# A change to a kernel

A Trainium2 kernel in Tile. Each change is traced through the code before it is run; then its result is given, and at the end why.

## The inputs

The reference program's inputs, by name, type and shape:

~~~text
x: float32 [1, 4096, 512]
ctx_1024: float32 [1, 3202, 512]
itok_BxS2_4_31999: int32 [1, 3202]
ctxb_2048x64: float32 [1, 3202, 64]
L0_xattn_A: float32 [64, 64]
L0_xattn_Bmat: float32 [512, 64]
L0_xattn_Cmat: float32 [64, 512]
L0_xattn_W_in: float32 [512, 512]
L0_xattn_b_in: float32 [512]
L0_xattn_W_qkv: float32 [1536, 512]
L0_xattn_b_qkv: float32 [1536]
L0_xattn_W_o: float32 [512, 512]
L0_xattn_b_o: float32 [512]
L0_xattn_W_prog: float32 [512, 64]
L0_xattn_b_prog: float32 [512]
L0_xattn_g1: float32 [512]
L0_xattn_beta1: float32 [512]
L0_xattn_g2: float32 [512]
L0_xattn_beta2: float32 [512]
~~~

## The kernel

This version passes the check below. Parts that the changes do not touch are left out, as marked.

~~~python
from contextlib import ExitStack
import concourse.bass as bass
import concourse.tile as tile
from concourse import mybir
from concourse.masks import make_identity
from concourse._compat import with_exitstack
F32 = mybir.dt.float32
BF16 = mybir.dt.bfloat16
I32 = mybir.dt.int32
AF = mybir.ActivationFunctionType
ALU = mybir.AluOpType
AX = mybir.AxisListType
PSUM = bass.MemoryType.PSUM
DRAM = bass.MemoryType.DRAM
T, S2, H, NH, HD, NS = 4096, 3202, 512, 8, 64, 64
P = 128
NC = H // P
NCH = 26
CK = 124
NDC = NCH // 2
GC = 4
QB = 512
NQB = T // QB
NT = QB // P
QU = QB // 2
LAG = 3
EPS = 1e-5
L = 16
WARM = 8
NCK = T // L // 2
TOL = 2.0**-21
def keys(c):
    return CK if c < GC else CK - 1
def key0(c):
    return c * (CK - 1) + min(c, GC)
# ... lines 36 to 58 left out
):
    nc = tc.nc
    dram = ctx.enter_context(tc.tile_pool(name="dram", bufs=1, space=DRAM))
    x1d = dram.tile([T, H], F32, name="x1d")
    kd = dram.tile([NC, NDC, P, 2 * CK], F32, name="kd")
    vd = dram.tile([NC, NDC, CK, 2, P], F32, name="vd")
    const = ctx.enter_context(tc.tile_pool(name="const", bufs=1))
    u = const.tile([P, L, NCK], F32, name="u")
    ident = const.tile([P, P], F32, name="ident")
    make_identity(nc, ident)
    ones = const.tile([P, HD], F32, name="ones")
    nc.vector.memset(ones, 1.0)
    neg_half = const.tile([P, 1], F32, name="neg_half")
    nc.gpsimd.memset(neg_half, -0.5)
    g1s = const.tile([P, NC], F32, name="g1s")
    be1s = const.tile([P, NC], F32, name="be1s")
    g2s = const.tile([P, NC], F32, name="g2s")
    be2s = const.tile([P, NC], F32, name="be2s")
    bqkv = const.tile([P, 3 * NC], F32, name="bqkv")
    wc = const.tile([P, NC, NS], F32, name="wc")
    bu = const.tile([P, 1], F32, name="bu")
    rowb = const.tile([P, H], F32, name="rowb")
    modb = const.tile([P, H], F32, name="modb")
    a_t = const.tile([P, P], F32, name="a_t")
    nc.vector.memset(a_t, 0.0)
    actx = ctx.enter_context(ExitStack())
    kv = actx.enter_context(tc.tile_pool(name="kv", bufs=1))
    wq = kv.tile([P, NC, H], F32, name="wq")
    wo = kv.tile([P, NC, H], F32, name="wo")
    ln = actx.enter_context(tc.tile_pool(name="ln", bufs=2))
    def normalize(xt, n, name, later=False, pool=None):
        pool = pool or ln
        st = pool.tile([P, nc.vector.BN_STATS_DIM], F32, tag="st", name=f"st_{name}")
        nc.vector.bn_stats(st[:n], xt[:n])
        mv = pool.tile([P, nc.vector.BN_AGGR_DIM], F32, tag="mv", name=f"mv_{name}")
        nc.vector.bn_aggr(mv[:n], st[:n])
        ve = pool.tile([P, 1], F32, tag="ve", name=f"ve_{name}")
        nc.gpsimd.tensor_scalar(ve[:n], mv[:n, 1:2], EPS, None, ALU.add)
        rstd = pool.tile([P, 1], F32, tag="rstd", name=f"rstd_{name}")
        nc.gpsimd.tensor_tensor(rstd[:n], ve[:n], neg_half[:n], ALU.pow)
        nmr = pool.tile([P, 1], F32, tag="nmr", name=f"nmr_{name}")
        nc.gpsimd.tensor_scalar(
            nmr[:n], mv[:n, 0:1], rstd[:n], -1.0, ALU.mult, ALU.mult
        )
        def scaled():
            xh = pool.tile([P, H], F32, tag="xh", name=f"xh_{name}")
            nc.scalar.activation(
                xh[:n], xt[:n], AF.Identity, bias=nmr[:n], scale=rstd[:n]
            )
            return xh
        return scaled if later else scaled()
    def transposes(pool, tag, xh, n, name):
        tp = pool.tile([P, NC, P], F32, tag=tag, name=f"tp_{name}")
        for c in range(NC):
            nc.tensor.transpose(
                tp[:, c, :n], xh[:n, c * P : (c + 1) * P], ident[:n, :n]
            )
        return tp[:, :, :n]
    xp_ = actx.enter_context(tc.tile_pool(name="xp", bufs=2))
    xnp = actx.enter_context(tc.tile_pool(name="xnp", bufs=2))
    qp = actx.enter_context(tc.tile_pool(name="qp", bufs=6))
    ps_m = actx.enter_context(tc.tile_pool(name="ps_m", bufs=2, space=PSUM))
    qt = {}
    def queries(Q, fetched=None):
        xns = []
        for half in range(2):
            xn = xnp.tile([P, NC, QU], F32, tag="xn", name=f"xn_{Q}_{half}")
            xns.append(xn)
            for t in range(NT // 2):
                r = Q * QB + half * QU + t * P
                if fetched:
                    xt = fetched[:, half * (NT // 2) + t, :]
                else:
                    xt = xp_.tile([P, H], F32, tag="x", name=f"x_{r}", bufs=3)
                    nc.sync.dma_start(xt, x[r : r + P, :])
                    yield False
                scaled = normalize(xt, P, f"x{r}", later=True)
                yield False
                yield False
                xh = scaled()
                yield False
                tp = transposes(ps_m, "m", xh, P, f"x{r}")
                yield True
                nc.scalar.copy(xn[:, :, t * P : (t + 1) * P], tp)
                yield False
                yield False
        for hp in range(NC):
            pq = ps_m.tile([P, 512], F32, tag="m", name=f"pq_{Q}_{hp}")
            for half in range(2):
                for i in range(NC):
                    nc.tensor.matmul(
                        pq[:, half * QU : (half + 1) * QU],
                        wq[:, i, hp * P : (hp + 1) * P],
                        xns[half][:, i, :],
                        start=(i == 0),
                        stop=(i == NC - 1),
                    )
            yield True
            t = qp.tile([P, QB], F32, tag="q", name=f"q_{Q}_{hp}")
            nc.scalar.activation(
                t, pq, AF.Identity, bias=bias[:, hp : hp + 1], scale=HD**-0.5
            )
            qt[Q, hp] = t
            yield False
    prep = ExitStack()
    kps = prep.enter_context(tc.tile_pool(name="kps", bufs=2, space=PSUM))
    wp = prep.enter_context(tc.tile_pool(name="wkv", bufs=1))
    cin = prep.enter_context(tc.tile_pool(name="cin", bufs=3))
    ctp = prep.enter_context(tc.tile_pool(name="cT", bufs=2))
    wsrc = wqkv_t.rearrange("(c p) o -> p c o", p=P)
    bias = const.tile([P, 3 * NC], F32, name="bias")
    wk = wp.tile([P, NC, H], F32, name="wk")
    wv = wp.tile([P, NC, H], F32, name="wv")
    raw = [wp.tile([P, NC, H], F32, name=f"raw_{k}") for k in "qkv"]
    def fetch_w(k, queue, part=slice(0, NC)):
        queue.dma_start(raw[k][:, part], wsrc[:, part, k * H : (k + 1) * H])
    def gain(k, w):
        for i in range(NC):
            nc.vector.tensor_scalar(
                w[:, i, :], raw[k][:, i, :], g1s[:, i : i + 1], None, ALU.mult
            )
    def shift(k):
        pr = ps_m.tile([P, 512], F32, tag="m", name=f"pr_{k}")
        for i in range(NC):
            nc.tensor.matmul(
                pr[0:1, :], be1s[:, i : i + 1], raw[k][:, i, :],
                start=(i == 0), stop=(i == NC - 1),
            )
        yield
        row = wp.tile([1, H], F32, name=f"shift_{k}")
        nc.vector.tensor_copy(row, pr[0:1, :])
        yield
        pb = ps_m.tile([P, 512], F32, tag="m", name=f"pb_{k}")
        for o in range(NC):
            nc.tensor.matmul(
                pb[:, o : o + 1], row[:, o * P : (o + 1) * P], ones[0:1, 0:1],
                start=True, stop=True,
            )
        yield
        nc.vector.tensor_tensor(
            bias[:, k * NC : (k + 1) * NC],
            pb[:, :NC],
            bqkv[:, k * NC : (k + 1) * NC],
            ALU.add,
        )
        yield
    def side():
        fetch_w(0, nc.scalar)
        yield from shift(2)
        win = wp.tile([P, NC, H], F32, name="win")
        nc.scalar.dma_start(win, w_in.rearrange("(c p) i -> p c i", p=P))
        bm = wp.tile([P, NC, NS], F32, name="bm")
        nc.scalar.dma_start(bm, bmat.rearrange("(c p) s -> p c s", p=P))
        bi = wp.tile([P, NC], F32, name="bi")
# ... lines 213 to 215 left out
        cb = wp.tile([P, S2 // P, NS], F32, name="cb")
        a = S2 // P * P
        nc.scalar.dma_start(cb, ctxb[:a, :].rearrange("(p c) d -> p c d", p=P))
        cb2 = wp.tile([S2 - a, NS], F32, name="cb2")
        nc.scalar.dma_start(cb2, ctxb[a:, :])
        x0 = wp.tile([P, NT, H], F32, name="x0")
# ... lines 222 to 225 left out
        wp_t = wp.tile([NS, H], F32, name="wp_t")
        nc.scalar.dma_start(wp_t, wprog_t)
        for k in (0, NS):
            nc.scalar.dma_start(a_t[k : k + NS, k : k + NS], at)
        yield
        nc.scalar.dma_start(wo, wo_t.rearrange("(c p) o -> p c o", p=P))
        pw = ps_m.tile([P, 512], F32, tag="m", name="pw")
        for c in range(NC):
            nc.tensor.matmul(
                pw[:NS, :], bm[:, c, :], win[:, c, :], start=(c == 0), stop=(c == NC - 1)
            )
        yield
        wct = wp.tile([NS, H], F32, name="wct")
        nc.vector.tensor_copy(wct, pw[:NS, :])
        yield
        pt = ps_m.tile([P, NC, P], F32, tag="m", name="pt")
        for i in range(NC):
            nc.tensor.transpose(
                pt[:, i, :NS], wct[:, i * P : (i + 1) * P], ident[:NS, :NS]
            )
        yield
        wcr = wp.tile([P, NC, NS], F32, name="wcr")
# ... lines 248 to 253 left out
        pb = ps_m.tile([P, 512], F32, tag="m", name="pb")
        for c in range(NC):
            nc.tensor.matmul(
                pb[:NS, 0:1], bm[:, c, :], bi[:, c : c + 1], start=(c == 0), stop=False
            )
# ... lines 259 to 265 left out
        sums = wp.tile([P, NS], F32, name="sums")
        nc.vector.tensor_reduce(sums, cb.rearrange("p c d -> p d c"), AX.X, ALU.add)
        nc.scalar.dma_start(x0, x[:QB, :].rearrange("(t p) h -> p t h", p=P))
        yield
        pm = ps_m.tile([P, 512], F32, tag="m", name="pm")
        for i, t in enumerate((sums, cb2)):
            n = t.shape[0]
            nc.tensor.matmul(
                pm[:NS, 0:1], t, ones[:n, 0:1], start=(i == 0), stop=(i == 1)
            )
        yield
        mean = wp.tile([NS, 1], F32, name="mean")
        nc.vector.tensor_scalar(mean, pm[:NS, 0:1], 1.0 / S2, None, ALU.mult)
        yield
        for dst, terms in (
            (modb, [(mean, wp_t)]),
            (rowb, [(bias[:, 2 * NC + c : 2 * NC + c + 1], wo[:, c, :]) for c in range(NC)]),
        ):
            pr = ps_m.tile([P, 512], F32, tag="m", name="pr")
            for i, (left, right) in enumerate(terms):
                nc.tensor.matmul(
                    pr, left.to_broadcast([left.shape[0], P]), right,
                    start=(i == 0), stop=(i == len(terms) - 1),
# ... lines 289 to 294 left out
    def load_chunk(c):
        if c < NCH:
            n = keys(c)
            xt = cin.tile([CK, H], F32, tag="cx", name=f"cx_{c}", bufs=8)
            nc.sync.dma_start(xt[:n], ctx_in[key0(c) : key0(c) + n, :])
            cxs[c] = xt
    def norm_chunk(c):
        if c < NCH:
            xhs[c] = normalize(cxs.pop(c), keys(c), f"c{c}", pool=cin)
    def turn_chunk(c):
        if c < NCH:
            g, n = c // GC, keys(c)
            if c % GC == 0:
                cts[g] = ctp.tile([P, NC, GC * CK], F32, tag="ct", name=f"ct_{g}")
            o = key0(c) - key0(g * GC)
            copy = nc.vector.tensor_copy if c % 2 else nc.scalar.copy
            copy(cts[g][:, :, o : o + n], transposes(kps, "t", xhs.pop(c), n, f"c{c}"))
    with tc.manual_schedule():
# ... lines 313 to 331 left out
        first = shift(1)
        for c in range(NCH):
# ... lines 334 to 337 left out
            pv = kps.tile([P, 512], F32, tag="v", name=f"pv_{c}")
# ... lines 339 to 347 left out
            vs = cin.tile([CK, NC, P], F32, tag="vs", name=f"vs_{c}")
# ... lines 349 to 362 left out
            for hp in range(NC):
                pk = kps.tile([P, 512], F32, tag="k", name=f"pk_{g}_{hp}")
# ... lines 365 to 372 left out
                ks = cin.tile([P, GC * CK], F32, tag="ks", name=f"ks_{g}_{hp}")
# ... lines 374 to 384 left out
    lctx = ExitStack()
    ps_s = lctx.enter_context(tc.tile_pool(name="ps_s", bufs=2, space=PSUM))
    ps_b = lctx.enter_context(tc.tile_pool(name="ps_b", bufs=1, space=PSUM))
    ps_o = lctx.enter_context(tc.tile_pool(name="ps_o", bufs=1, space=PSUM))
    accp = actx.enter_context(tc.tile_pool(name="accp", bufs=2))
    op = actx.enter_context(tc.tile_pool(name="op", bufs=6))
    small = actx.enter_context(tc.tile_pool(name="small", bufs=2))
    kp = lctx.enter_context(tc.tile_pool(name="kp", bufs=NDC))
    sp_ = lctx.enter_context(tc.tile_pool(name="sp_", bufs=NDC + LAG + 4))
    o_t = {}
    def scores(w, c):
        n, q = keys(2 * c), w["q"]
        s = ps_s.tile([P, 2, 2, QU], F32, tag="s", name=f"s_{w['name']}_{c}")
        for b in range(2):
            for a in range(2):
                r = slice(a * HD, (a + 1) * HD)
                nc.tensor.matmul(
                    s[:n, a, b, :],
                    kts[(*w["at"][:2], c)][r, b * n : (b + 1) * n],
                    q[r],
                    start=True,
                    stop=True,
                )
        t = sp_.tile([CK, 2, 2, QU], F32, tag="s", name=f"p_{w['name']}_{c}")
        w["s"][c] = t
        w["ps"] = s
        nc.scalar.copy(t[:n], s[:n])
    def running(w, c):
        n, s = keys(2 * c), w["ps"]
        if c == 0:
            w["top"] = w["s"][0]
            return
        before = w["top"]
        if c == 1:
            w["top"] = accp.tile([CK, 2, 2, QU], F32, tag="top", name=f"top_{w['name']}")
        nc.vector.tensor_tensor(w["top"][:n], s[:n], before[:n], ALU.max)
    def maximum(w):
        m = small.tile([P, 2, 2], F32, tag="m", name=f"m_{w['name']}")
        tps = []
        for t in range(2):
            tp = ps_m.tile([P, 2, 2, CK], F32, tag="m", name=f"tt_{w['name']}_{t}")
            tps.append(tp)
            for a in range(2):
                for b in range(2):
                    nc.tensor.transpose(
                        tp[:, a, b, :],
                        w["top"][:, a, b, t * P : (t + 1) * P],
                        ident[:CK, :CK],
                    )
        yield
        for t in range(2):
            nc.vector.tensor_reduce(
                m[:, t, :], tps[t].rearrange("p a b k -> p a (b k)"), AX.X, ALU.max
            )
        yield
        mb = ps_b.tile([P, 2, QU], F32, tag="b", name=f"mb_{w['name']}")
        w["mb"] = mb
        for t in range(2):
            for a in range(2):
                nc.tensor.transpose(
                    mb[:CK, a, t * P : (t + 1) * P],
                    m[:, t, a : a + 1].to_broadcast([P, CK]),
                    ident,
                )
    def subtract(w, c):
        n, t = keys(2 * c), w["s"][c]
        nc.vector.tensor_tensor(
            t[:n],
            t[:n],
            w["mb"][:n].unsqueeze(2).to_broadcast([n, 2, 2, QU]),
            ALU.subtract,
        )
    def weights(w, c):
        n, t = keys(2 * c), w["s"][c]
        nc.scalar.activation(t[:n], t[:n], AF.Exp)
        if w["last"] and c in PE_SUMS:
            return
        before = w.get("acc")
        if before is None:
            w["acc"] = t
            return
        if c == 1:
            w["acc"] = accp.tile([CK, 2, 2, QU], F32, tag="acc", name=f"acc_{w['name']}")
        nc.gpsimd.tensor_tensor(w["acc"][:n], t[:n], before[:n], ALU.add)
    def product(w, c):
        n, t = keys(2 * c), w["s"].pop(c)
        if c == 0:
            w["po"] = ps_o.tile([P, 2, QU], F32, tag="o", name=f"po_{w['name']}")
        for b in range(2):
            for a in range(2):
                nc.tensor.matmul(
                    w["po"][a * HD : (a + 1) * HD, 0, :],
                    vts[(*w["at"][:2], c)][:n, b, a * HD : (a + 1) * HD],
                    t[:n, a, b, :],
                    start=(c == 0 and b == 0),
                    stop=(c == NDC - 1 and b == 1),
                )
        if w["last"] and c in PE_SUMS:
            if c == PE_SUMS[0]:
                w["pd"] = ps_m.tile([P, 512], F32, tag="m", name=f"pd_{w['name']}")
            sums(w["pd"], t, n, c == PE_SUMS[0], False)
    def sums(pd, t, n, start, stop):
        for b in range(2):
            for a in range(2):
                nc.tensor.matmul(
                    pd[a * HD : (a + 1) * HD, :QU],
                    ones[:n],
                    t[:n, a, b, :],
                    start=(start and b == 0),
                    stop=(stop and b == 1),
                )
    def finish_last(w):
        Q, hp, half = w["at"]
        o = o_t[Q, hp][:, half * QU : (half + 1) * QU]
        nc.scalar.copy(o, w["po"][:, 0, :])
        sums(w["pd"], w["acc"], CK, False, True)
        rd = op.tile([P, QU], F32, tag="rd", name="rd_last", bufs=1)
        for t in range(2):
            nc.vector.reciprocal(
                rd[:, t * P : (t + 1) * P], w["pd"][:, t * P : (t + 1) * P]
            )
        nc.vector.tensor_tensor(o, o, rd, ALU.mult)
    def finish(w):
        Q, hp, half = w["at"]
        name = w["name"]
        if half == 0:
            o_t[Q, hp] = op.tile([P, QB], F32, tag="o", name=f"o_{Q}_{hp}")
        o = o_t[Q, hp][:, half * QU : (half + 1) * QU]
        nc.scalar.copy(o, w["po"][:, 0, :])
        acc = w["acc"]
        both = accp.tile([CK, 2, QU], F32, tag="both", name=f"both_{name}", bufs=1)
        nc.gpsimd.tensor_tensor(both, acc[:, :, 0, :], acc[:, :, 1, :], ALU.add)
        yield False
        yield False
        pd = ps_m.tile([P, 2, 2, CK], F32, tag="m", name=f"pd_{name}")
        for t in range(2):
            for a in range(2):
                nc.tensor.transpose(
                    pd[:, t, a, :], both[:, a, t * P : (t + 1) * P], ident[:CK, :CK]
                )
        yield True
        rd = small.tile([P, 2, 2], F32, tag="rd", name=f"rd_{name}")
        nc.vector.tensor_reduce(rd, pd, AX.X, ALU.add)
        nc.vector.reciprocal(rd, rd)
        wide = op.tile([P, 2, 2, HD], F32, tag="rd", name=f"wide_{name}", bufs=1)
        nc.scalar.copy(wide, rd.unsqueeze(3).to_broadcast([P, 2, 2, HD]))
        yield False
        yield False
        rb = ps_m.tile([P, 512], F32, tag="m", name=f"rb_{name}")
        for t in range(2):
            nc.tensor.transpose(
                rb[:, t * P : (t + 1) * P],
                wide[:, t].rearrange("p a d -> p (a d)"),
                ident,
            )
        yield True
        nc.vector.tensor_tensor(o, o, rb[:, :QU], ALU.mult)
        yield False
    def project(Q, tiles=range(NT), pools=None):
        xp, n_x, n_t = pools or (xp_, 3, 1)
        for t in tiles:
            r = Q * QB + t * P
            xt = xp.tile([P, H], F32, tag="x", name=f"xr_{r}", bufs=n_x)
            nc.sync.dma_start(xt, x[r : r + P, :])
            yield False
            nc.gpsimd.tensor_tensor(xt, xt, rowb, ALU.add)
            pa = ps_m.tile([P, H], F32, tag="m", name=f"pa_{r}")
            for c in range(NC):
                nc.tensor.matmul(
                    pa,
                    o_t[Q, c][:, t * P : (t + 1) * P],
                    wo[:, c, :],
                    start=(c == 0),
                    stop=(c == NC - 1),
                )
            yield True
            x1 = xp.tile([P, H], F32, tag="x1", name=f"x1_{r}")
            nc.vector.tensor_tensor(x1, pa, xt, ALU.add)
            scaled = normalize(x1, P, f"y{r}", later=True)
            xs = x1
            if Q == NQB - 1:
                nc.gpsimd.tensor_tensor(xt, x1, modb, ALU.add)
                xs = xt
            yield False
            yield False
            yield False
            xh = scaled()
            yield False
            nc.sync.dma_start(x1d[r : r + P, :], xs)
            tp = transposes(ps_m, "m", xh, P, f"y{r}")
            yield True
            xn = xp.tile([P, NC, P], F32, tag="xn2", name=f"xn2_{r}", bufs=n_t)
            nc.scalar.copy(xn, tp)
            yield False
            yield False
            half, c0 = divmod(r // L, NCK)
            hs = slice(half * NS, (half + 1) * NS)
            pu = ps_m.tile([P, P], F32, tag="m", name=f"pu_{r}")
            for c in range(NC):
                nc.tensor.matmul(
                    pu[hs], wc[:, c, :], xn[:, c, :], start=(c == 0), stop=(c == NC - 1)
                )
            yield True
            nc.vector.tensor_scalar(
                u[hs, :, c0 : c0 + P // L].rearrange("s j c -> s c j"),
                pu[hs].rearrange("s (c j) -> s c j", j=L),
                bu[hs],
                None,
                ALU.add,
            )
            yield False
    kts, vts = {}, {}
    def load_k(i, c):
        Q, hp, half = units[i]
        if half == 0:
            t = kp.tile([P, 2 * CK], F32, tag="k", name=f"k_{Q}_{hp}_{c}")
            n = 2 * keys(2 * c)
            nc.sync.dma_start(t[:, :n], kd[hp, c, :, :n])
            kts[Q, hp, c] = t
    def load_v(i, c):
        Q, hp, half = units[i]
        if half == 0:
            t = kp.tile([CK, 2, P], F32, tag="v", name=f"v_{Q}_{hp}_{c}")
            n = keys(2 * c)
            nc.sync.dma_start(t[:n], vd[hp, c, :n])
            vts[Q, hp, c] = t
    units = [(Q, hp, half) for Q in range(NQB) for hp in range(NC) for half in range(2)]
    steps = [(i, c) for i in range(len(units)) for c in range(NDC)]
    AHEAD = 4
    PE_SUMS = range(2, NDC, 2)
    ws, first, rest = {}, [], []
    held = {}
    def at(k):
        if 0 <= k < len(steps):
            return ws[steps[k][0]], steps[k][1]
    def background(more=True):
        for k, g in enumerate((first, rest)):
            for again in range(2):
                if not g or not (more or held.get(k)):
                    break
                was = held.get(k)
                held[k] = next(g[0], None)
                if held[k] is None:
                    g.pop(0)
                    continue
                if not was:
                    break
    with tc.manual_schedule():
        for g in range(AHEAD):
            load_k(*steps[g])
        for g in range(len(steps) + NDC + LAG + 2):
# ... lines 636 to 640 left out
            if g < len(steps):
                i, c = steps[g]
                Q, hp, half = units[i]
                if c == 0:
                    ws[i] = dict(
                        name=f"{Q}_{hp}_{half}", at=units[i], s={}, last=i == len(units) - 1,
                        q=qt[Q, hp][:, half * QU : (half + 1) * QU],
                    )
                    if (hp, half) == (1, 1) and Q + 1 < NQB:
                        rest.append(queries(Q + 1))
            now, prev, sub, exp, mul = at(g), at(g - 1), at(b), at(b - 1), at(b - 2)
            ends = {k: at(g - k)[0] for k in (1, 2, 3) if at(g - k) and at(g - k)[1] == NDC - 1}
            if 3 in ends and sub:
                subtract(*sub)
            if prev:
                running(*prev)
            if exp:
                weights(*exp)
            if now:
                scores(*now)
            if 3 not in ends and sub:
                subtract(*sub)
            if 2 in ends:
                next(ends[2]["max"])
            if mul:
                product(*mul)
                if mul[0]["last"] and mul[1] == NDC - 1:
                    finish_last(mul[0])
                elif mul[1] == NDC - 1:
                    first.append(finish(mul[0]))
                    if mul[0]["at"][1:] == (NC - 1, 1):
                        rest.insert(0, project(mul[0]["at"][0]))
            if 3 in ends:
                next(ends[3]["max"], None)
            background(more=1 not in ends)
            if 1 in ends:
                ends[1]["max"] = maximum(ends[1])
                next(ends[1]["max"])
        while first or rest:
            background()
    lctx.close()
    tp_ = ctx.enter_context(tc.tile_pool(name="tp_", bufs=1))
    x1r = x1d.rearrange("(v c j) o -> v j c o", v=2, j=L)
# ... lines 684 to 686 left out
    def fetch(v, j, c0, c1, name):
        if (v, j) not in rows or c0 == 0:
            rows[v, j] = tp_.tile([P, H], F32, tag="row", name=f"row_{name}_{v}_{j}", bufs=2 * L)
        t = rows[v, j][c0:c1]
        nc.sync.dma_start(t, x1r[v, j, c0:c1])
        if c0 == 0:
            nc.gpsimd.tensor_tensor(t, t, modb[:c1], ALU.add)
    tails = [project(NQB - 1, (t,), (tp_, NT, NT)) for t in range(NT)]
    for g in tails:
        next(g)
    for j in range(L):
        fetch(0, j, 0, NCK, "c")
        fetch(1, j, 0, done, "c")
    while tails:
        for g in list(tails):
            if next(g, None) is None:
                tails.remove(g)
    for j in range(L):
        fetch(1, j, done, NCK, "c")
    sp = tp_
    c2 = sp.tile([P, H], F32, name="c2")
    for k in (0, NS):
        nc.scalar.dma_start(c2[k : k + NS], cmat)
    a_half = sp.tile([P, P], F32, name="a_half")
    nc.vector.tensor_scalar(a_half, a_t, 0.5, None, ALU.mult)
    thp = ctx.enter_context(tc.tile_pool(name="thp", bufs=2))
    ps_z = ctx.enter_context(tc.tile_pool(name="ps_z", bufs=3, space=PSUM))
    ps_y = ctx.enter_context(tc.tile_pool(name="ps_y", bufs=3, space=PSUM))
    us = sp.tile([P, NCK], F32, name="us")
# ... lines 716 to 718 left out
    he = [sp.tile([P, NCK], F32, name=f"he{i}") for i in range(2)]
    h = sp.tile([P, L, NCK], F32, name="h")
    ok = sp.tile([P, NCK], F32, name="ok")
    def move(dst, t):
        nc.vector.tensor_copy(dst[:, 1:], t[:, : NCK - 1])
        nc.vector.tensor_copy(dst[NS:, 0:1], t[:NS, NCK - 1 :])
    def sweep(first, start, name, each=None):
        banks = {}
        for j in range(first, L):
            q = j // 4
            if q not in banks:
                z = ps_z.tile([P, 4, NCK], F32, tag="z", name=f"z_{name}_{q}")
# ... lines 731 to 747 left out
            th = thp.tile([P, NCK], F32, tag="th", name=f"th_{name}_{j}")
# ... lines 749 to 752 left out
    def output(j, name):
        s = thp.tile([P, NCK], F32, tag="st", name=f"st_{name}_{j}")
        nc.vector.scalar_tensor_tensor(s, h[:, j, :], 0.5, u[:, j, :], ALU.mult, ALU.add)
        pys = []
        for v in range(2):
            r = slice(v * NS, (v + 1) * NS)
            py = ps_y.tile([P, H], F32, tag="y", name=f"py_{name}_{j}_{v}")
            pys.append(py)
            nc.tensor.matmul(py, s[r], c2[r], start=True, stop=True)
        for v, py in enumerate(pys):
# ... lines 763 to 772 left out
    top = sp.tile([P, 1], F32, name="top")
# ... lines 774 to 777 left out
    df = sp.tile([P, NCK], F32, name="df")
# ... lines 779 to 784 left out
    bad = sp.tile([P, 1], F32, name="bad")
    nc.vector.tensor_reduce(bad, ok, AX.X, ALU.add, negate=True)
    nc.vector.tensor_scalar(bad, bad, float(NCK), None, ALU.add)
    pbad = ps_y.tile([P, H], F32, tag="y", name="pbad")
    nc.tensor.matmul(pbad[0:1, 0:1], bad, ones[:, 0:1], start=True, stop=True)
    nbad = sp.tile([1, 1], I32, name="nbad")
# ... lines 791 to 801 left out
def _columns(a):
    return a.reshape(-1, P).T
_L = "L0_xattn_"
_INS = [
# ... lines 806 to 824 left out
def kernel(**inputs):
# ... lines 826 to 832 left out
    for name, lay in _INS:
# ... lines 834 to 836 left out
        args.append(
            nc.dram_tensor(
# ... lines 839 to 841 left out
    args.append(nc.dram_tensor("out_dram", (T, H), F32, kind="ExternalOutput").ap())
# ... lines 843 to 847 left out
~~~

## The check

Each version is built for the chip and then run in the instruction-level simulator with its race detector on. The run must end, and the outputs must be finite and agree with the reference within bounds. A version can fail by a data race, a semaphore race, a deadlock, NaN or inf, wrong values, a read of memory that it has not written, or a refusal by the build. The simulator fills memory that was never written with NaN and refuses most reads of bytes that still belong to an earlier tile. Tile gives a tile its slot at its first write; tiles of one tag take their slots in the order in which the code first writes them, while other ready work may be reordered; a deadlock over slots is found when the kernel is built.

## Change 1, to the kernel above

~~~diff
--- before.py
+++ after.py
@@ -107,6 +107,28 @@
             )
             return xh
         return scaled if later else scaled()
+    def normalized(xt, name, got):
+        xh = ln.tile([P, H], F32, tag="xh", name=f"xh_{name}")
+        total = ln.tile([P, 1], F32, tag="total", name=f"total_{name}")
+        nc.scalar.activation(xh, xt, AF.Identity, accum_out=total)
+        yield "head"
+        mean = ln.tile([P, 1], F32, tag="mean", name=f"mean_{name}")
+        nc.gpsimd.tensor_scalar(mean, total, -1.0 / H, None, ALU.mult)
+        yield "head"
+        yield "head"
+        square = ln.tile([P, 1], F32, tag="square", name=f"square_{name}")
+        nc.scalar.activation(xh, xt, AF.Square, bias=mean, accum_out=square)
+        yield "head"
+        ve = ln.tile([P, 1], F32, tag="ve", name=f"ve_{name}")
+        nc.gpsimd.tensor_scalar(ve, square, 1.0 / H, EPS, ALU.mult, ALU.add)
+        rstd = ln.tile([P, 1], F32, tag="rstd", name=f"rstd_{name}")
+        nc.gpsimd.tensor_tensor(rstd, ve, neg_half, ALU.pow)
+        nmr = ln.tile([P, 1], F32, tag="nmr", name=f"nmr_{name}")
+        nc.gpsimd.tensor_tensor(nmr, mean, rstd, ALU.mult)
+        yield "head"
+        yield "head"
+        nc.scalar.activation(xh, xt, AF.Identity, bias=nmr, scale=rstd)
+        got.append(xh)
     def transposes(pool, tag, xh, n, name):
         tp = pool.tile([P, NC, P], F32, tag=tag, name=f"tp_{name}")
         for c in range(NC):
@@ -115,51 +137,57 @@
             )
         return tp[:, :, :n]
     xp_ = actx.enter_context(tc.tile_pool(name="xp", bufs=2))
-    xnp = actx.enter_context(tc.tile_pool(name="xnp", bufs=2))
+    xnp = actx.enter_context(tc.tile_pool(name="xnp", bufs=1))
     qp = actx.enter_context(tc.tile_pool(name="qp", bufs=6))
-    ps_m = actx.enter_context(tc.tile_pool(name="ps_m", bufs=2, space=PSUM))
+    ps_m = actx.enter_context(tc.tile_pool(name="ps_m", bufs=1, space=PSUM))
+    ps_f = actx.enter_context(tc.tile_pool(name="ps_f", bufs=1, space=PSUM))
+    turns = [ps_m, ps_f]
+    def bank(name, shape=(P, 512)):
+        turns.reverse()
+        return turns[0].tile(list(shape), F32, tag="m", name=name)
     qt = {}
     def queries(Q, fetched=None):
-        xns = []
-        for half in range(2):
-            xn = xnp.tile([P, NC, QU], F32, tag="xn", name=f"xn_{Q}_{half}")
-            xns.append(xn)
-            for t in range(NT // 2):
-                r = Q * QB + half * QU + t * P
-                if fetched:
-                    xt = fetched[:, half * (NT // 2) + t, :]
-                else:
-                    xt = xp_.tile([P, H], F32, tag="x", name=f"x_{r}", bufs=3)
-                    nc.sync.dma_start(xt, x[r : r + P, :])
-                    yield False
-                scaled = normalize(xt, P, f"x{r}", later=True)
-                yield False
-                yield False
-                xh = scaled()
-                yield False
-                tp = transposes(ps_m, "m", xh, P, f"x{r}")
-                yield True
-                nc.scalar.copy(xn[:, :, t * P : (t + 1) * P], tp)
-                yield False
-                yield False
+        xn = xnp.tile([P, NC, QB], F32, tag="xn", name=f"xn_{Q}")
+        def load(t):
+            r = Q * QB + t * P
+            xt = xp_.tile([P, H], F32, tag="x", name=f"x_{r}", bufs=3)
+            nc.sync.dma_start(xt, x[r : r + P, :])
+            return xt
+        for t in range(NT):
+            name = f"x{Q}_{t}"
+            if fetched:
+                xh = normalize(fetched[:, t, :], P, name)
+                yield "pe"
+                tp = transposes(turns[t % 2], "m", xh, P, name)
+            else:
+                xt, got = load(t), []
+                yield "head"
+                yield "head"
+                yield from normalized(xt, name, got)
+                yield "pe"
+                tp = transposes(ps_m, "m", got[0], P, name)
+            yield "head"
+            nc.scalar.copy(xn[:, :, t * P : (t + 1) * P], tp)
         for hp in range(NC):
-            pq = ps_m.tile([P, 512], F32, tag="m", name=f"pq_{Q}_{hp}")
-            for half in range(2):
-                for i in range(NC):
-                    nc.tensor.matmul(
-                        pq[:, half * QU : (half + 1) * QU],
-                        wq[:, i, hp * P : (hp + 1) * P],
-                        xns[half][:, i, :],
-                        start=(i == 0),
-                        stop=(i == NC - 1),
-                    )
-            yield True
+            name = f"pq_{Q}_{hp}"
+            yield "pe"
+            pq = bank(name) if fetched else ps_m.tile([P, 512], F32, tag="m", name=name)
+            for i in range(NC):
+                nc.tensor.matmul(
+                    pq,
+                    wq[:, i, hp * P : (hp + 1) * P],
+                    xn[:, i, :],
+                    start=(i == 0),
+                    stop=(i == NC - 1),
+                )
+                if i < NC - 1 and not fetched:
+                    yield "pe"
+            yield "head"
             t = qp.tile([P, QB], F32, tag="q", name=f"q_{Q}_{hp}")
             nc.scalar.activation(
                 t, pq, AF.Identity, bias=bias[:, hp : hp + 1], scale=HD**-0.5
             )
             qt[Q, hp] = t
-            yield False
     prep = ExitStack()
     kps = prep.enter_context(tc.tile_pool(name="kps", bufs=2, space=PSUM))
     wp = prep.enter_context(tc.tile_pool(name="wkv", bufs=1))
@@ -178,7 +206,7 @@
                 w[:, i, :], raw[k][:, i, :], g1s[:, i : i + 1], None, ALU.mult
             )
     def shift(k):
-        pr = ps_m.tile([P, 512], F32, tag="m", name=f"pr_{k}")
+        pr = bank(f"pr_{k}")
         for i in range(NC):
             nc.tensor.matmul(
                 pr[0:1, :], be1s[:, i : i + 1], raw[k][:, i, :],
@@ -188,7 +216,7 @@
         row = wp.tile([1, H], F32, name=f"shift_{k}")
         nc.vector.tensor_copy(row, pr[0:1, :])
         yield
-        pb = ps_m.tile([P, 512], F32, tag="m", name=f"pb_{k}")
+        pb = bank(f"pb_{k}")
         for o in range(NC):
             nc.tensor.matmul(
                 pb[:, o : o + 1], row[:, o * P : (o + 1) * P], ones[0:1, 0:1],
@@ -229,7 +257,7 @@
             nc.scalar.dma_start(a_t[k : k + NS, k : k + NS], at)
         yield
         nc.scalar.dma_start(wo, wo_t.rearrange("(c p) o -> p c o", p=P))
-        pw = ps_m.tile([P, 512], F32, tag="m", name="pw")
+        pw = bank("pw")
         for c in range(NC):
             nc.tensor.matmul(
                 pw[:NS, :], bm[:, c, :], win[:, c, :], start=(c == 0), stop=(c == NC - 1)
@@ -238,7 +266,7 @@
         wct = wp.tile([NS, H], F32, name="wct")
         nc.vector.tensor_copy(wct, pw[:NS, :])
         yield
-        pt = ps_m.tile([P, NC, P], F32, tag="m", name="pt")
+        pt = bank("pt", (P, NC, P))
         for i in range(NC):
             nc.tensor.transpose(
                 pt[:, i, :NS], wct[:, i * P : (i + 1) * P], ident[:NS, :NS]
@@ -251,7 +279,7 @@
                 wc[:, i, :], wcr[:, i, :], g2s[:, i : i + 1], None, ALU.mult
             )
         yield
-        pb = ps_m.tile([P, 512], F32, tag="m", name="pb")
+        pb = bank("pb")
         for c in range(NC):
             nc.tensor.matmul(
                 pb[:NS, 0:1], bm[:, c, :], bi[:, c : c + 1], start=(c == 0), stop=False
@@ -267,7 +295,7 @@
         nc.vector.tensor_reduce(sums, cb.rearrange("p c d -> p d c"), AX.X, ALU.add)
         nc.scalar.dma_start(x0, x[:QB, :].rearrange("(t p) h -> p t h", p=P))
         yield
-        pm = ps_m.tile([P, 512], F32, tag="m", name="pm")
+        pm = bank("pm")
         for i, t in enumerate((sums, cb2)):
             n = t.shape[0]
             nc.tensor.matmul(
@@ -281,7 +309,7 @@
             (modb, [(mean, wp_t)]),
             (rowb, [(bias[:, 2 * NC + c : 2 * NC + c + 1], wo[:, c, :]) for c in range(NC)]),
         ):
-            pr = ps_m.tile([P, 512], F32, tag="m", name="pr")
+            pr = bank("pr")
             for i, (left, right) in enumerate(terms):
                 nc.tensor.matmul(
                     pr, left.to_broadcast([left.shape[0], P]), right,
@@ -390,7 +418,7 @@
     op = actx.enter_context(tc.tile_pool(name="op", bufs=6))
     small = actx.enter_context(tc.tile_pool(name="small", bufs=2))
     kp = lctx.enter_context(tc.tile_pool(name="kp", bufs=NDC))
-    sp_ = lctx.enter_context(tc.tile_pool(name="sp_", bufs=NDC + LAG + 4))
+    sp_ = lctx.enter_context(tc.tile_pool(name="sp_", bufs=NDC + LAG + 5))
     o_t = {}
     def scores(w, c):
         n, q = keys(2 * c), w["q"]
@@ -420,10 +448,8 @@
         nc.vector.tensor_tensor(w["top"][:n], s[:n], before[:n], ALU.max)
     def maximum(w):
         m = small.tile([P, 2, 2], F32, tag="m", name=f"m_{w['name']}")
-        tps = []
         for t in range(2):
-            tp = ps_m.tile([P, 2, 2, CK], F32, tag="m", name=f"tt_{w['name']}_{t}")
-            tps.append(tp)
+            tp = ps_f.tile([P, 2, 2, CK], F32, tag="m", name=f"tt_{w['name']}_{t}")
             for a in range(2):
                 for b in range(2):
                     nc.tensor.transpose(
@@ -431,12 +457,11 @@
                         w["top"][:, a, b, t * P : (t + 1) * P],
                         ident[:CK, :CK],
                     )
-        yield
-        for t in range(2):
+            yield
             nc.vector.tensor_reduce(
-                m[:, t, :], tps[t].rearrange("p a b k -> p a (b k)"), AX.X, ALU.max
-            )
-        yield
+                m[:, t, :], tp.rearrange("p a b k -> p a (b k)"), AX.X, ALU.max
+            )
+            yield
         mb = ps_b.tile([P, 2, QU], F32, tag="b", name=f"mb_{w['name']}")
         w["mb"] = mb
         for t in range(2):
@@ -446,6 +471,7 @@
                     m[:, t, a : a + 1].to_broadcast([P, CK]),
                     ident,
                 )
+        yield
     def subtract(w, c):
         n, t = keys(2 * c), w["s"][c]
         nc.vector.tensor_tensor(
@@ -505,50 +531,57 @@
             )
         nc.vector.tensor_tensor(o, o, rd, ALU.mult)
     def finish(w):
+        name, acc = w["name"], w["acc"]
         Q, hp, half = w["at"]
-        name = w["name"]
         if half == 0:
             o_t[Q, hp] = op.tile([P, QB], F32, tag="o", name=f"o_{Q}_{hp}")
         o = o_t[Q, hp][:, half * QU : (half + 1) * QU]
         nc.scalar.copy(o, w["po"][:, 0, :])
-        acc = w["acc"]
         both = accp.tile([CK, 2, QU], F32, tag="both", name=f"both_{name}", bufs=1)
         nc.gpsimd.tensor_tensor(both, acc[:, :, 0, :], acc[:, :, 1, :], ALU.add)
-        yield False
-        yield False
-        pd = ps_m.tile([P, 2, 2, CK], F32, tag="m", name=f"pd_{name}")
+        yield "head"
+        yield "head"
+        yield "head"
+        yield "pe"
+        pd = ps_f.tile([P, 2, 2, CK], F32, tag="m", name=f"pd_{name}")
         for t in range(2):
             for a in range(2):
                 nc.tensor.transpose(
                     pd[:, t, a, :], both[:, a, t * P : (t + 1) * P], ident[:CK, :CK]
                 )
-        yield True
+        yield "head"
         rd = small.tile([P, 2, 2], F32, tag="rd", name=f"rd_{name}")
-        nc.vector.tensor_reduce(rd, pd, AX.X, ALU.add)
+        wide = op.tile([P, 2, 2, HD], F32, tag="rd", name=f"wide_{name}", bufs=1)
+        junk = wide.rearrange("p t a d -> p (t a d)")[:, :CK]
+        for t in range(2):
+            for a in range(2):
+                nc.scalar.activation(
+                    junk, pd[:, t, a, :], AF.Identity, accum_out=rd[:, t, a : a + 1]
+                )
+        yield "head"
         nc.vector.reciprocal(rd, rd)
-        wide = op.tile([P, 2, 2, HD], F32, tag="rd", name=f"wide_{name}", bufs=1)
         nc.scalar.copy(wide, rd.unsqueeze(3).to_broadcast([P, 2, 2, HD]))
-        yield False
-        yield False
-        rb = ps_m.tile([P, 512], F32, tag="m", name=f"rb_{name}")
+        yield "head"
+        yield "pe"
+        rb = ps_f.tile([P, 512], F32, tag="m", name=f"rb_{name}")
         for t in range(2):
             nc.tensor.transpose(
                 rb[:, t * P : (t + 1) * P],
                 wide[:, t].rearrange("p a d -> p (a d)"),
                 ident,
             )
-        yield True
+        yield "head"
         nc.vector.tensor_tensor(o, o, rb[:, :QU], ALU.mult)
-        yield False
-    def project(Q, tiles=range(NT), pools=None):
-        xp, n_x, n_t = pools or (xp_, 3, 1)
+    def project(Q, tiles, pools=None):
+        xp, n_x, n_t, ps = pools or (xp_, 3, 1, ps_m)
         for t in tiles:
             r = Q * QB + t * P
             xt = xp.tile([P, H], F32, tag="x", name=f"xr_{r}", bufs=n_x)
             nc.sync.dma_start(xt, x[r : r + P, :])
-            yield False
+            yield "head"
             nc.gpsimd.tensor_tensor(xt, xt, rowb, ALU.add)
-            pa = ps_m.tile([P, H], F32, tag="m", name=f"pa_{r}")
+            yield "pe"
+            pa = ps.tile([P, H], F32, tag="m", name=f"pa_{r}")
             for c in range(NC):
                 nc.tensor.matmul(
                     pa,
@@ -557,42 +590,42 @@
                     start=(c == 0),
                     stop=(c == NC - 1),
                 )
-            yield True
+                if c < NC - 1:
+                    yield "pe"
+            yield "head"
             x1 = xp.tile([P, H], F32, tag="x1", name=f"x1_{r}")
             nc.vector.tensor_tensor(x1, pa, xt, ALU.add)
-            scaled = normalize(x1, P, f"y{r}", later=True)
-            xs = x1
-            if Q == NQB - 1:
+            if pools:
+                scaled = normalize(x1, P, f"y{r}", later=True)
                 nc.gpsimd.tensor_tensor(xt, x1, modb, ALU.add)
-                xs = xt
-            yield False
-            yield False
-            yield False
-            xh = scaled()
-            yield False
-            nc.sync.dma_start(x1d[r : r + P, :], xs)
-            tp = transposes(ps_m, "m", xh, P, f"y{r}")
-            yield True
+                yield "head"
+                got = [scaled()]
+                nc.sync.dma_start(x1d[r : r + P, :], xt)
+            else:
+                got = []
+                yield "head"
+                nc.sync.dma_start(x1d[r : r + P, :], x1)
+                yield from normalized(x1, f"y{r}", got)
+            yield "pe"
+            tp = transposes(ps, "m", got[0], P, f"y{r}")
+            yield "head"
             xn = xp.tile([P, NC, P], F32, tag="xn2", name=f"xn2_{r}", bufs=n_t)
             nc.scalar.copy(xn, tp)
-            yield False
-            yield False
+            yield "pe"
             half, c0 = divmod(r // L, NCK)
             hs = slice(half * NS, (half + 1) * NS)
-            pu = ps_m.tile([P, P], F32, tag="m", name=f"pu_{r}")
+            pu = ps.tile([P, P], F32, tag="m", name=f"pu_{r}")
             for c in range(NC):
                 nc.tensor.matmul(
                     pu[hs], wc[:, c, :], xn[:, c, :], start=(c == 0), stop=(c == NC - 1)
                 )
-            yield True
-            nc.vector.tensor_scalar(
+            yield "head"
+            nc.scalar.activation(
                 u[hs, :, c0 : c0 + P // L].rearrange("s j c -> s c j"),
                 pu[hs].rearrange("s (c j) -> s c j", j=L),
-                bu[hs],
-                None,
-                ALU.add,
-            )
-            yield False
+                AF.Identity,
+                bias=bu[hs],
+            )
     kts, vts = {}, {}
     def load_k(i, c):
         Q, hp, half = units[i]
@@ -612,23 +645,31 @@
     steps = [(i, c) for i in range(len(units)) for c in range(NDC)]
     AHEAD = 4
     PE_SUMS = range(2, NDC, 2)
-    ws, first, rest = {}, [], []
-    held = {}
+    ws = {}
+    beside = {"finish": [], "a": [], "b": [], "queries": []}
+    waits, owner = {}, []
     def at(k):
         if 0 <= k < len(steps):
             return ws[steps[k][0]], steps[k][1]
-    def background(more=True):
-        for k, g in enumerate((first, rest)):
-            for again in range(2):
-                if not g or not (more or held.get(k)):
-                    break
-                was = held.get(k)
-                held[k] = next(g[0], None)
-                if held[k] is None:
-                    g.pop(0)
-                    continue
-                if not was:
-                    break
+    def advance(k, what):
+        if not beside[k] or waits.get(k, "head") != what:
+            return False
+        waits[k] = next(beside[k][0], None)
+        if waits[k] is None:
+            beside[k].pop(0)
+            waits.pop(k)
+        return True
+    def heads():
+        for k in beside:
+            if advance(k, "head") and owner == [k]:
+                owner.clear()
+    def tail():
+        if advance("finish", "pe"):
+            return
+        for k in owner or ("a", "b", "queries"):
+            if advance(k, "pe"):
+                owner[:] = [k]
+                break
     with tc.manual_schedule():
         for g in range(AHEAD):
             load_k(*steps[g])
@@ -646,38 +687,46 @@
                         name=f"{Q}_{hp}_{half}", at=units[i], s={}, last=i == len(units) - 1,
                         q=qt[Q, hp][:, half * QU : (half + 1) * QU],
                     )
-                    if (hp, half) == (1, 1) and Q + 1 < NQB:
-                        rest.append(queries(Q + 1))
+                    if (hp, half) == (1, 0) and Q + 1 < NQB:
+                        beside["queries"].append(queries(Q + 1))
             now, prev, sub, exp, mul = at(g), at(g - 1), at(b), at(b - 1), at(b - 2)
             ends = {k: at(g - k)[0] for k in (1, 2, 3) if at(g - k) and at(g - k)[1] == NDC - 1}
             if 3 in ends and sub:
                 subtract(*sub)
             if prev:
                 running(*prev)
+            for k in (2, 3):
+                if k in ends:
+                    next(ends[k]["max"])
             if exp:
                 weights(*exp)
+            heads()
             if now:
                 scores(*now)
             if 3 not in ends and sub:
                 subtract(*sub)
-            if 2 in ends:
-                next(ends[2]["max"])
             if mul:
-                product(*mul)
+                w, c = mul
+                for k in (c - 1, c) if c % 2 else (c,) if c == NDC - 1 else ():
+                    product(w, k)
                 if mul[0]["last"] and mul[1] == NDC - 1:
                     finish_last(mul[0])
                 elif mul[1] == NDC - 1:
-                    first.append(finish(mul[0]))
+                    beside["finish"].append(finish(mul[0]))
+                    waits["finish"] = "head"
+                    advance("finish", "head")
                     if mul[0]["at"][1:] == (NC - 1, 1):
-                        rest.insert(0, project(mul[0]["at"][0]))
-            if 3 in ends:
-                next(ends[3]["max"], None)
-            background(more=1 not in ends)
-            if 1 in ends:
-                ends[1]["max"] = maximum(ends[1])
-                next(ends[1]["max"])
-        while first or rest:
-            background()
+                        for k in range(2):
+                            beside["ab"[k]].append(project(mul[0]["at"][0], range(k, NT, 2)))
+            for k in (1, 2, 3):
+                if k in ends:
+                    w = ends[k]
+                    if k == 1:
+                        w["max"] = maximum(w)
+                    next(w["max"])
+            if not ends:
+                tail()
+        assert not any(beside.values()), beside
     lctx.close()
     tp_ = ctx.enter_context(tc.tile_pool(name="tp_", bufs=1))
     x1r = x1d.rearrange("(v c j) o -> v j c o", v=2, j=L)
@@ -691,7 +740,9 @@
         nc.sync.dma_start(t, x1r[v, j, c0:c1])
         if c0 == 0:
             nc.gpsimd.tensor_tensor(t, t, modb[:c1], ALU.add)
-    tails = [project(NQB - 1, (t,), (tp_, NT, NT)) for t in range(NT)]
+    lastx = ExitStack()
+    ps_t = lastx.enter_context(tc.tile_pool(name="ps_t", bufs=5, space=PSUM))
+    tails = [project(NQB - 1, (t,), (tp_, NT, NT, ps_t)) for t in range(NT)]
     for g in tails:
         next(g)
     for j in range(L):
@@ -701,6 +752,7 @@
         for g in list(tails):
             if next(g, None) is None:
                 tails.remove(g)
+    lastx.close()
     for j in range(L):
         fetch(1, j, done, NCK, "c")
     sp = tp_
~~~

### Trace

1. Hunks in order.
 - `normalized` is added. It has one `xh` tile (tag "xh", pool `ln`, bufs=2) and new tags total, mean and square.
 - `xnp` and `ps_m` drop to bufs=1. `ps_f` (1 bank) and `bank()` are new.
 - `queries` has one `xn` of [P,NC,QB] and yields "head"/"pe".
 - `shift` and `side` take PSUM through `bank()`.
 - `sp_` gets one slot more (NDC+LAG+5 = 21).
 - `maximum` runs one `ps_f` tile per t, with five yields.
 - `finish` uses `ps_f`, and four ACT accumulations replace the reduce.
 - `project` spreads its matmuls over tails and uses `normalized` in the loop.
 - `background` becomes `advance`, `heads` and `tail` over four lists with one `owner`.
 - The main loop moves `maximum` and runs products in pairs.
 - The tail opens `ps_t` with 5 banks.

2. PSUM. Prep has `kps` tags t, v, k × 2 = 6, plus 2 = 8. The loop has `ps_s` 2 banks × 2 = 4, `ps_b` 1, `ps_o` 1, plus 2 = 8. The tail has 5+2 = 7, and then `ps_z` 3 + `ps_y` 3 + 2 = 8. It fits.

3. SBUF in the loop, with tiles rounded to 32 bytes.
 - const 14912, kv 16384, ln 4608 (taking st and mv as 32 bytes each), xp 12288, xnp 8192, qp 12288.
 - accp 18432, op 13312, small 128, kp 13×(992+1024) = 26208, sp_ 21×4096 = 86016.
 - Sum: 212768. The Trainium skill gives about 208 KiB usable (about 212,800), so only some tens of bytes remain. It is narrow, and left-out lines could add a tile, but the printed tiles fit.

4. The offset b is in left-out lines (636 to 640). The bound `len(steps) + NDC + LAG + 2` and the rule that subtract comes first when `3 in ends` fit only b = g-16. That makes mul = at(g-18).

5. `maximum`. With a unit ending at g0, the calls are: late g0+1 (transposes t=0), early g0+2 (reduce), late g0+2 (transposes t=1), early g0+3 (reduce), late g0+3 (`mb`). Five nexts meet five yields. The previous unit's last `subtract` stands at the top of g0+3, before `mb` is rewritten. Closed.

6. `ps_f` between `finish` and `maximum`. Let p count steps from a unit end. `finish` is appended at p=5 and reaches "pe" at p=8; `pd` is written in that tail. ACT sums it at p=9, the reciprocal runs at p=10, `rb` is written at p=11 and read at p=12. `maximum` uses `ps_f` only at p=1..3. There is no overlap. `rd` and `junk` are written before they are read.

7. Pair products. An even c is held one step longer, and the extra `sp_` slot covers it. c=12 runs alone through `(c,) if c == NDC - 1`. Fine.

8. Is the `xh` tag of `ln`, with 2 slots, enough for three generators a, b and queries? Each holds `xh` from its first activation until its transposes. Take Q=1, with R = g minus the end of unit (0,3,1). `project(0)` is appended at R=18 and `queries(2)` at R=27. `queries(1)` started 104 steps before R=27, runs alone with roughly 65 steps of work, and is done before R=18. No tail runs at p=1..3 (R=27..29, 40..42, 53..55). `finish` takes the tail at p=8 and p=11.

9. First trips.
 - a: xt load R=19, rowb add R=20, `pa` matmuls in the tails of R=20, 22, 23, 25, x1 at R=26, `xh_a` written R=27, last activation R=33, transposes in the tail of R=33.
 - b: `pa` at R=26, 30, 31, 32, x1 at R=33, `xh_b` written R=34.
 - queries: load R=27, `xh` written R=29, last activation R=35, transposes in the tail of R=36.
 - At R=34 the live tiles are those of queries and b; a's was read at R=33. Two slots suffice here, by one step.

10. Second trips.
 - queries loads at R=37 and writes its second `xh` (q1) at R=39. It reaches "pe" at R=45.
 - a's second tile: `pa` at R=38, 39, 43, 44, x1 at R=45.
 - Tail R=45: a waits for "head", so the order `("a", "b", "queries")` gives it to b, whose transposes read `xh_b`. queries is passed over.
 - R=46: a writes `xh_a2`; live are q1 and a2. The tail goes to b again (`pu`). R=47: the tail is finish's.
 - R=48: b, already on its second tile, takes the tail with `pa` c=0 and becomes owner. It keeps it at R=49, 51 and 52 (R=50 is finish's).
 - a2's last activation is at R=52, so a is at "pe", but the owner is b.
 - R=53: b's x1 clears the owner. R=53 to 55 have `ends`, so no tail runs.
 - R=54: `heads()` resumes b into `normalized`: `nc.scalar.activation(xh, xt, AF.Identity, accum_out=total)` writes a third `xh`. q1 and a2 both still await their transposes, which come in the tail of R=56 at the earliest.

11. Can that write simply wait? It stands on ACT ahead of R=54's `nc.scalar.copy(t[:n], s[:n])`, because `heads()` comes before `scores`. The Trainium skill describes ACT as a strict FIFO, so that copy stays behind it. PE can run scores of R=54 and 55 into slots whose copies are already ahead on ACT. The scores of R=56 need the `ps_s` slot of R=54 (bufs=2), which is not freed before the blocked copy has run. Transposes in the tail of R=56 come after those scores on PE, and matmuls run in program order.
 The cycle is: ACT `xh` write → PE transposes → PE scores of R=56 → ACT copy of R=54 → ACT `xh` write. The block is under `tc.manual_schedule()`, so the written order is taken as kept.

12. Remaining places.
 - `project(0)` at R=25 reads `o_t[Q,3]` in half 0, already final.
 - `o` slots: o(Q+1,2) is first written 65 steps after the append; the last `pa` comes 34 steps after it.
 - The end assertion needs the lists empty; about 60 "pe" turns per Q against 80 tails leave room, though the owner rule delays queries.
 - In the tail each generator holds one `ps_t` tile against 5 slots, and strings are not None, so the loop ends.

13. Weighing. Capacities, `maximum`, `finish` and the pair products close. Step 10 finds a third `xh` asked of two slots at R=54, on the first Q where project and queries run together, and step 11 gives the closed ring. It follows from the written order and needs no unlucky timing. What is left uncertain is whether the scheduler could move the write past the copy. The forecast is a deadlock over the slots of `xh`, found at the build.

Verdict before the run: it deadlocks (chance of passing: 8 in 100).

### Result

The version deadlocked.

~~~text
DeadlockException: Deadlock detected!
Tile xh_y384_4610 (needed by I-4612, InstActivation from kernel.py::113) is waiting for a slot of tag 'xh' of pool 'ln' (bufs=2); all of that tag's slots are held by xh_x2_1_4245, xh_y256_4411.
Tile v_1_2_0_4875 (needed by I-4876, InstDMACopy from kernel.py::642) is waiting for a slot of tag 'v' of pool 'kp' (bufs=13); all of that tag's slots are held by v_1_1_0_4240, v_1_1_10_4493, v_1_1_11_4513, v_1_1_12_4545, v_1_1_1_4265, v_1_1_2_4287, v_1_1_3_4313, v_1_1_4_4335, v_1_1_5_4363, v_1_1_6_4383, v_1_1_7_4405, v_1_1_8_4438, v_1_1_9_4461.
If the tiles on a line above must be live at the same time, raise bufs= for their tag or give some of them another tag.
  line 895, in kernel: with _tile.TileContext(nc) as tc:
~~~

## Trying a fix

Steps 10 and 11 found this fault: `xh_y384_4610` is b's third `xh`, while `xh_x2_1_4245` and `xh_y256_4411` await transposes; `v_1_2_0_4875` only follows. Normalizing into `xt` keeps each tile in its generator's slot. `xn2` (`n_t` 1, shared by a and b) risks the same ring.

~~~diff
--- before.py
+++ after.py
@@ -109,7 +109,7 @@
         return scaled if later else scaled()
     def normalized(xt, name, got):
-        xh = ln.tile([P, H], F32, tag="xh", name=f"xh_{name}")
+        junk = ln.tile([P, H], F32, tag="xh", name=f"js_{name}")
         total = ln.tile([P, 1], F32, tag="total", name=f"total_{name}")
-        nc.scalar.activation(xh, xt, AF.Identity, accum_out=total)
+        nc.scalar.activation(junk, xt, AF.Identity, accum_out=total)
         yield "head"
         mean = ln.tile([P, 1], F32, tag="mean", name=f"mean_{name}")
@@ -118,5 +118,6 @@
         yield "head"
         square = ln.tile([P, 1], F32, tag="square", name=f"square_{name}")
-        nc.scalar.activation(xh, xt, AF.Square, bias=mean, accum_out=square)
+        junk = ln.tile([P, H], F32, tag="xh", name=f"jq_{name}")
+        nc.scalar.activation(junk, xt, AF.Square, bias=mean, accum_out=square)
         yield "head"
         ve = ln.tile([P, 1], F32, tag="ve", name=f"ve_{name}")
@@ -128,6 +129,6 @@
         yield "head"
         yield "head"
-        nc.scalar.activation(xh, xt, AF.Identity, bias=nmr, scale=rstd)
-        got.append(xh)
+        nc.scalar.activation(xt, xt, AF.Identity, bias=nmr, scale=rstd)
+        got.append(xt)
     def transposes(pool, tag, xh, n, name):
         tp = pool.tile([P, NC, P], F32, tag=tag, name=f"tp_{name}")
@@ -610,5 +611,8 @@
             tp = transposes(ps, "m", got[0], P, f"y{r}")
             yield "head"
-            xn = xp.tile([P, NC, P], F32, tag="xn2", name=f"xn2_{r}", bufs=n_t)
+            if pools:
+                xn = xp.tile([P, NC, P], F32, tag="xn2", name=f"xn2_{r}", bufs=n_t)
+            else:
+                xn = got[0].rearrange("p (c t) -> p c t", c=NC)
             nc.scalar.copy(xn, tp)
             yield "pe"
~~~

Each scratch `xh` now ends with its own activation, so no later transposes hold it. Tag `x` needs at most one of 3 slots per generator, `x1` one of 2 for a and b; `xp` gives up 2048 bytes in the loop. The overwrite of `x1` waits for the earlier store to `x1d`. The remaining risk is a second fault in the tail, in the left-out lines or in another tag with few slots. Chance of passing: 77 in 100.

The patched version passed the check.

The pass confirms that the patch cures the ring over `xh`; it was not run on a chip. The words "b's third `xh`" are false: `range(k, NT, 2)` makes y384 b's second tile, the third one live. The `xn2` hunk was not tested alone, so that risk is unproven. Given up is some overlap: `xt` stays held until the transposes, and the overwrite of `x1` waits for its store. A third slot for `xh` alone would take 2048 bytes more, and step 3 finds almost nothing left in the loop, so by that count it needs room made elsewhere.

## Why change 1 failed

The deciding rule, read from the name of the call and in agreement with the result, is that under `tc.manual_schedule()` the written order stands. A write that waits for a slot must therefore not be written, on an in-order engine, ahead of work that its release needs. The order within ACT and PE comes from the Trainium skill.

Before the change, `background` advanced only the first generator of `rest`, so one `xh` was live in that loop.

On a chip. The build stops while the instructions are being ordered, so no program exists and nothing reaches a chip.

The trace in hindsight. Steps 9 to 11 decided it: the recounted R=39, 46 and 54 and the two holders agree with the message.

Step 4's b = g-16 rests on left-out lines. The `v` wait was not foreseen.

The first result settles step 13's doubt whether the scheduler might move the write past the copy: it did not. The closing assertion held, since the message comes from the `with _tile.TileContext(nc) as tc:` line, on leaving which the instructions are ordered, so the kernel's code had already run to its end. The patched version passed, so the order past the block closes too, and the `v` wait went without an edit to `kp`.

To carry over. When one serial list of generators becomes several advanced side by side, count per shared tag the tiles alive at once, through steps where the freeing work is skipped. Then check whether the write that waits for a slot stands on an in-order engine ahead of work the release needs.
